# A change to a kernel

A Trainium2 kernel in raw Bass. Each change is traced through the code before it is run; then its result is given, and at the end why.

## The inputs

From the reference program:

~~~python
kernel_name = 'mk_xattn_seq_d4_seqx_r8_4c3444'
~~~

The reference program's inputs, by name, type and shape:

~~~text
x: float32 [8, 128, 256]
ctx_2048: float32 [8, 128, 256]
mask_BxS2_ik0: int32 [8, 128]
mask_BxS2_bf1: bool [8, 128]
mask_Bx1x2048_bf1: bool [8, 1, 256]
L0_xattn_Wqkv0: float32 [3072, 128]
L0_xattn_Wqkv1: float32 [3072, 128]
L0_xattn_Winj0: float32 [3072, 128]
L0_xattn_Winj1: float32 [3072, 128]
L0_xattn_Wo: float32 [128, 1024]
L0_xattn_bo: float32 [128]
L0_xattn_r_w_bias: float32 [16, 64]
L1_xattn_q_w: float32 [256, 256]
L1_xattn_q_b: float32 [256]
L1_xattn_kv_w: float32 [256, 512]
L1_xattn_kv_b: float32 [512]
L1_xattn_out_w: float32 [256, 256]
L1_xattn_out_b: float32 [256]
L1_xattn_postnorm_w: float32 [256]
L1_xattn_mlp_w1: float32 [256, 1024]
L1_xattn_mlp_b1: float32 [1024]
L1_xattn_mlp_w2: float32 [1024, 256]
L1_xattn_mlp_b2: float32 [256]
L2_xattn_ln1_w: float32 [256]
L2_xattn_ln1_b: float32 [256]
L2_xattn_q_w: float32 [256, 256]
L2_xattn_q_b: float32 [256]
L2_xattn_k_w: float32 [256, 256]
L2_xattn_k_b: float32 [256]
L2_xattn_v_w: float32 [256, 256]
L2_xattn_v_b: float32 [256]
L2_xattn_cproj_w: float32 [256, 256]
L2_xattn_cproj_b: float32 [256]
L2_xattn_ln2_w: float32 [256]
L2_xattn_ln2_b: float32 [256]
L2_xattn_fc_w: float32 [256, 1024]
L2_xattn_fc_b: float32 [1024]
L2_xattn_proj_w: float32 [1024, 256]
L2_xattn_proj_b: float32 [256]
L3_xattn_Wq: float32 [128, 128]
L3_xattn_bq: float32 [128]
L3_xattn_Wk: float32 [128, 128]
L3_xattn_bk: float32 [128]
L3_xattn_Wv: float32 [128, 128]
L3_xattn_bv: float32 [128]
~~~

## The kernel

This version passes the check below. Parts that the changes do not touch are left out, as marked.

~~~python
from contextlib import ExitStack
import concourse.bass as bass
from concourse import mybir
from concourse.alu_op_type import AluOpType as ALU
F32 = mybir.dt.float32
BF16 = mybir.dt.bfloat16
I32 = mybir.dt.int32
U8 = mybir.dt.uint8
ACT = mybir.ActivationFunctionType
AX_X = mybir.AxisListType.X
P = 128
B = 8
D = 256
NH = 16
HG = 4
NG = NH // HG
# ... lines 17 to 28 left out
NROWS = sum(n for _, n in ROWS.values())
STEPS = {0: 4, 1: 2, 2: 1, 3: 4}
# ... lines 31 to 48 stand in the diff
        "q3", "qp3"]
LAST = [u for u in BODY if u not in PROJ]
# ... lines 51 to 57 left out
def build(nc, z_in, ctxT_in, ctx_in, mask1, mask2, mask3, w0, wo, w1qk, w1v, w1o, w1a, w1b,
          w2qkv, w2o, w2a, w2b, w3, cols_in, rows_in, ident_in, hmask_in, sel_in, out):
    with ExitStack() as stack:
        def sb(name, shape, dt=F32):
            return stack.enter_context(nc.sbuf_tensor(name, shape, dt))
        def ps(name):
# ... lines 64 to 70 stand in the diff
        W0 = sb("W0", [P, 6, 4, 512])
        WO = sb("WO", [P, 8, P])
        W1QK = sb("W1QK", [P, 2, 2, D])
        W1V = sb("W1V", [P, 2, D])
        W1O = sb("W1O", [P, NG, D])
        W2QKV = sb("W2QKV", [P, 3, 2, D])
        W2O = sb("W2O", [P, NG, D])
        WA = sb("WA", [P, 2, 1024])
        WB = sb("WB", [P, 8, D])
        W3 = sb("W3", [P, 3, P])
        cols = sb("cols", [P, NCOLS])
# ... lines 82 to 90 stand in the diff
        A0 = work[:, 0:8 * D].rearrange("p (c l) -> p c l", l=D)
        Q12 = work[:, 0:NH * P].rearrange("p (h l) -> p h l", l=P)
        Q3 = work[:].rearrange("p (h l) -> p h l", l=D)
        X, T, G = (work[:, 1024 * i:1024 * i + 1024] for i in range(3))
# ... lines 95 to 100 left out
        K0 = sb("K0", [P, 8, D])
        K0b = sb("K0b", [P, 2, 2, D], BF16)
# ... lines 103 to 109 stand in the diff
        nmT0 = sb("nmT0", [P, 2, D], BF16)
        U3 = sb("U3", [P, NG, D])
        x0, lat, junk, rec = (U3[:, i, :] for i in range(4))
# ... lines 113 to 123 left out
        junk3 = Ax[:, 0:2, :].rearrange("p g k -> p (g k)")
# ... lines 125 to 131 left out
        stat = sb("stat", [P, 16])
        gate = sb("gate", [P, 3])
        half = sb("half", [P, 1])
# ... lines 135 to 144 left out
        m3 = sb("m3", [P, D])
        xm = sb("xm", [P, D])
        xn = xm
        stat3 = sb("stat3", [P, 4])
        C3 = sb("C3", [P, 4, D])
        scratch = nc.dram_tensor("scratch", [P, NG, D], F32, kind="Internal").ap()
# ... lines 151 to 156 left out
        ld_w0 = [sem(f"ld_w0_{i}") for i in range(6)]
        (ld_proj, ld_cols, ld_par, ld_rows, ld_wo, ld_w1, ld_w2, ld_w3, ld_mlp, ld_ctx, ld_res, ld_msk, ld_c3,
         st_u3, st_out) = (sem(n) for n in (
             "ld_proj", "ld_cols", "ld_par", "ld_rows", "ld_wo", "ld_w1", "ld_w2", "ld_w3", "ld_mlp", "ld_ctx",
             "ld_res", "ld_msk", "ld_c3", "st_u3", "st_out"))
        const_p, const_v = sem("const_p"), sem("const_v")
        mx_full = [sem(f"mx_full{i}") for i in range(2)]
        gp_full = [sem(f"gp_full{i}") for i in range(2)]
# ... lines 165 to 170 stand in the diff
             "Q0", "Qb", "K0", "V0", "A0", "x0", "x0T", "var0", "pow0", "latT", "lat", "hT", "qs",
             "Qx", "K1", "K1b", "V1", "K2",
             "K2b", "V2", "K3", "K3b", "v3", "V3", "Ax", "U3"))
        (s_res1, s_res2, s_xa, s_ssq, s_var, s_pow, s_xb, s_oT, s_X, s_sq, s_T, s_th, s_G, s_x1, s_x3) = (
            sem("s_" + n) for n in ("res1", "res2", "xa", "ssq", "var", "pow", "xb", "oT", "X", "sq", "T", "th",
                                    "G", "x1", "x3"))
        (s_msk, s_xm, s_nst, s_ninv, s_xn, s_v, s_std, s_o3) = (
            sem("s_" + n) for n in ("msk", "xm", "nst", "ninv", "xn", "v", "std", "o3"))
        v_step, p_step, f_step, v_apart, p_apart, n_apart = (
            sem(n) for n in ("v_step", "p_step", "f_step", "v_apart", "p_apart", "n_apart"))
        def is_first(b):
            return isinstance(b, int) and b == 0
# ... lines 183 to 201 left out
        by_tile = {"x0": s_x0,  "qs": s_qs, "K1": s_K1, "V1": s_V1,
                   "xa": s_xa, "oT": s_oT, "X": s_X, "K2": s_K2, "x1": s_x1, "V2": s_V2, "K3": s_K3,
                   "v3": s_v3, "x3": s_x3, "Q0": s_Q0, "K0": s_K0, "V0": s_V0}
# ... lines 205 to 207 left out
        def mx_bank_taken(b, n):
            L, g, u = MX_UNITS[n - 2]
# ... lines 210 to 222 stand in the diff
        def wait(eng, s, value):
            if isinstance(value, int) and value <= 0:
                return
            eng.wait_ge(s, value)
        class Apart:
            def __init__(self, eng, scratch, s, per_batch):
                self.eng, self.scratch, self.s, self.per_batch = eng, scratch, s, per_batch
            def begin(self, b):
                self.b, self.n = b, 0
            def wait(self, *waits):
                for s, v in waits:
                    wait(self.eng, s, v)
                wait(self.eng, self.s, self.b * self.per_batch + self.n)
                self.eng.tensor_tensor(self.scratch, half[:], half[:], ALU.add).then_inc(self.s, 1)
                self.n += 1
            def end(self):
                assert self.n == self.per_batch, self.n
        class Chain:
            def __init__(self, eng, s, per_batch):
                self.eng, self.s, self.per_batch = eng, s, per_batch
            def begin(self, b):
                self.b, self.n = b, 0
            def step(self, instruction, apart=None):
                instruction.then_inc(self.s, 1)
                self.n += 1
                if apart is not None:
                    apart.wait((self.s, self.b * self.per_batch + self.n))
                else:
                    self.eng.wait_ge(self.s, self.b * self.per_batch + self.n)
            def end(self):
                assert self.n == self.per_batch, self.n
# ... lines 254 to 294 left out
        def _(sp):
# ... lines 296 to 319 left out
            def body(b):
# ... lines 321 to 346 left out
                for half in range(2):
# ... lines 348 to 351 left out
                    for q in range(3):
                        for g in (2 * half, 2 * half + 1):
                            src = scratch.rearrange("(s r) g i -> g s r i", r=32)[g][:, 8 * q:8 * q + 8, :]
# ... lines 355 to 359 left out
        def _(pe):
            def project(name, o, k):
                bank, n = o.at(name)
# ... lines 363 to 367 left out
                if name[0] in "qk":
                    for c in range(2):
                        piece, at = divmod((2 * i + c + (8 if name[0] == "k" else 0)) * P, 512)
                        pe.wait_ge(ld_w0[piece], 16)
                        for s in range(2):
                            dst = GP[bank][:, c * D + s * P:c * D + s * P + P]
# ... lines 374 to 384 left out
            def maxima_pass(b, L, Kb, mrow, ready):
# ... lines 386 to 394 left out
                def maxima_pair(g, u):
# ... lines 396 to 398 left out
                    for s in range(2):
                        for i in range(2):
                            half = slice(64 * i, 64 * i + 64)
# ... lines 402 to 406 left out
                def maxima(g, u):
                    n = MX_UNITS.index((L, g, u))
                    dst = MX[n % 2]
# ... lines 410 to 412 left out
                    if mrow is not None:
                        keys = mrow.shape[1]
                        pe.matmul(dst[:].rearrange("p (a k) -> p a k", k=keys), sel[:, 0, :],
                                  mrow.unsqueeze(1).to_broadcast([P, 512 // keys, keys]), start=True, stop=False,
                                  skip_group_check=True)
# ... lines 418 to 449 left out
            def attention0(b, o, make, between):
                def scores(k):
# ... lines 452 to 455 left out
                    for r in range(2):
                        half = slice(64 * r, 64 * r + 64)
                        wait(pe, p_ready, SC_N * b + n - 1 + r)
                        pe.matmul(SC[r][:].rearrange("p (a l) -> p a l", l=D), sel[half, i, :],
                                  nmT0[half, g % 2, :].unsqueeze(1).to_broadcast([64, 2, D]),
                                  start=True, stop=False, skip_group_check=True)
                    for kc in range(2):
                        for r in range(2):
                            half = slice(64 * r, 64 * r + 64)
                            mm = pe.matmul(SC[r][:, kc * D:kc * D + D], K0[half, k, kc * P:kc * P + P],
                                           Q0[half, k, :], start=False, stop=True, skip_group_check=True)
# ... lines 467 to 495 stand in the diff
                        mm.then_inc(gp_full[bank], 1)
                for k in range(8):
                    for unit in order_of_maxima(0)[k]:
                        make(*unit)
# ... lines 500 to 518 stand in the diff
                    n = SC_BASE[L] + g * steps + u
                    heads, kc, w = unit_heads(L, g, u)
                    wait(pe, p_ready, SC_N * b + n - 1)
                    if u == 0:
                        pe.wait_ge(nmT_ready, shifts(b, L, g))
                    for j, h in enumerate(heads):
                        dst = SC[n % 2][:, j * w:j * w + w]
# ... lines 526 to 530 left out
                def pv(g, u):
                    n = SC_BASE[L] + g * steps + u
                    heads, kc, w = unit_heads(L, g, u)
                    m = PV_BASE[L] + (g // 2 if L == 3 else g)
                    pe.wait_ge(p_ready, SC_N * b + n + 1)
                    if u == 0 and (L < 3 or g % 2 == 0):
                        wait(pe, *pv_bank_taken(b, m))
                    at = w * (g % 2) if L == 3 else 0
                    for j, h in enumerate(heads):
                        s = 32 * (h % HG)
                        dst, v = PV[m % 2][s:s + 32, at:at + w], V(h, kc)
# ... lines 542 to 563 left out
            def body(b):
# ... lines 565 to 569 left out
                def begin(name, *ready):
                    bank, n = o.at(name)
                    pe.wait_ge(*o.bank_taken(name))
                    for s, v in ready:
                        pe.wait_ge(s, v)
                    return GP[bank], gp_full[bank]
# ... lines 576 to 587 left out
                def slots_out(name, W, which):
                    g, full = begin(name)
                    for s in range(NG):
                        pe.wait_ge(s_Ax, 8 * b + 4 * which + s + 1)
# ... lines 592 to 601 left out
                def mlp_out(name, which):
                    g, full = begin(name)
                    for f in range(8):
                        if f % 4 == 0:
                            pe.wait_ge(s_G, 4 * b + 2 * which + f // 4 + 1)
                        mm = pe.matmul(g[:, 0:D], G[:, f * P:f * P + P], WB[:, f, :], start=(f == 0), stop=(f == 7))
                    mm.then_inc(full, 1)
                attention0(b, o, maxima0(b), lambda: fill("kp0"))
                wait(pe, *pv_bank_taken(b, 8))
                pe.wait_ge(s_x0, b + 1)
                for c in range(2):
                    mm = pe.transpose(PV[0][:, c * P:c * P + P], x0[:, c * P:c * P + P], ident[:])
                mm.then_inc(s_x0T, 1)
                fill("kp1", "kp2")
                heads_T("q1", W1QK[:, 0], lambda c: hT[:, c, P:D], P, (s_hT, b + 1), (ld_w1, 48))
                heads_T("k1", W1QK[:, 1], lambda c: hT[:, c, :], D, (ld_ctx, 32 * b + 32))
                def v1(name, kc):
                    g, full = begin(name)
                    for c in range(2):
                        mm = pe.matmul(g[:, 0:D], hT[:, c, kc * P:kc * P + P], W1V[:, c, :],
                                       start=(c == 0), stop=(c == 1))
                    mm.then_inc(full, 1)
                v1("v1", 1)
                def amid1():
                    wait(pe, *pv_bank_taken(b, 9))
                    for c in range(2):
                        mm = pe.transpose(PV[1][:, c * P:c * P + P], hT[:, c, P:D], ident[:])
                    mm.then_inc(s_latT, 1)
                    v1("v1c", 0)
# ... lines 631 to 633 left out
                attention(b, o, 1, make, lambda h: K1[:, h // 8, :], lambda h, n: Q12[:, h:h + n, :],
                          lambda h, kc: V1[:, kc, h, :], (s_V1, 2 * b + 2), amid=amid1)
# ... lines 636 to 677 left out
                attention(b, o, 3, make, lambda h: K3[:], lambda h, n: Q3[:, h % 12:h % 12 + n, :],
                          lambda h, kc: V3[:, kc, h, :],
                          (s_V3, b + 1), beside=beside, amid=lambda: fill("qp3"))
# ... lines 681 to 687 stand in the diff
            every_batch(body)
        @block.scalar
        def _(act):
            def take(o, name):
                bank, n = o.at(name)
                act.wait_ge(gp_full[bank], n + 1)
                return GP[bank]
            def project(name, o):
# ... lines 696 to 700 left out
                else:
                    s, w = divmod(i, 2)
                    act.activation(V0[:, s, w * 512:w * 512 + 512], g[:], ACT.Copy).then_inc(s_V0, 1)
            def shift_rows(b, L, g):
                n = MX_UNITS.index((L, g, "T"))
                w = D if L in (0, 3) else P
                act.wait_ge(mx_full[n % 2], b * (MX_N // 2) + n // 2 + 1)
# ... lines 708 to 714 left out
            def cast(b, L, g):
                j = 4 * L + g - 2
                k, j = (b - 1, j + 16) if j < 0 else (b, j)
                wait(act, mx_done, SC_N * k + SC_BASE[j // 4] + (j % 4 + 1) * STEPS[j // 4])
                dst = Qb[:, g % 2]
                if L == 0:
# ... lines 721 to 723 left out
                    dst, src = Qb[:, g % 2, 0:2, :], Q0[:, 2 * g:2 * g + 2, :]
                elif L == 3:
                    act.wait_ge(s_Qx, 11 * b + 8 + g)
                    src = Q3[:, HG * (g % 3):HG * (g % 3) + HG, :]
                else:
                    act.wait_ge(s_Qx, 11 * b + 4 * (L - 1) + g + 1)
                    dst, src = Qb[:, g % 2, :, 0:P], Q12[:, HG * g:HG * g + HG, :]
# ... lines 731 to 737 stand in the diff
                            shift_rows(b, 0, g)
                    if k == 0:
                        cast(b, 0, 2)
                    for n in (2 * k, 2 * k + 1):
# ... lines 742 to 751 stand in the diff
                    kc = unit_heads(L, *divmod(n, steps))[1]
# ... lines 753 to 760 stand in the diff
                if L in (1, 2):
# ... lines 762 to 800 left out
            def body(b):
# ... lines 802 to 848 left out
                def squares():
                    act.wait_ge(s_v3, b + 1)
                    act.activation(V3[:, :, :, 8:16], V3[:, :, :, 0:8], ACT.Square).then_inc(s_V3, 1)
                mlp(b, 1, lambda: None, lambda: (squares(), keys_bf16(K3[:], K3b[:], s_K3, s_K3b)))
                fill("vp3")
                def sums(i):
                    act.wait_ge(pv_done, SC_N * b + SC_BASE[3] + 8 * i + 8)
                    wait(act, st_u3, 32 * b)
                    act.activation(U3[:, 2 * i:2 * i + 2, :].rearrange("p g i -> p (g i)"), PV[(PV_BASE[3] + i) % 2][:],
                                   ACT.Copy).then_inc(s_U3, 1)
                act.wait_ge(s_qs, 3 * b + 3)
                for h in range(HG):
                    act.activation(Q3[:, h, :], qs[:], ACT.Copy, scale=hmask[:, 8 + h:9 + h])
                def after(n):
                    if n == 10:
                        sums(0)
                    if n in (8, 12, 14) and not is_last(b):
# ... lines 866 to 888 stand in the diff
                dve.wait_ge(gp_full[bank], n + 1)
                return GP[bank]
# ... lines 891 to 896 left out
            def maxima(b, L, g, u):
# ... lines 898 to 901 left out
                if L == 0:
                    for v in (u, u + 1):
                        n = MX_UNITS.index((0, g, v))
                        dve.wait_ge(mx_full[n % 2], b * (MX_N // 2) + n // 2 + 1)
# ... lines 906 to 911 left out
                dve.wait_ge(mx_full[n % 2], b * (MX_N // 2) + n // 2 + 1)
                if halves == 2:
                    dst, a = nm[:, g % 2, :, u], 2
                elif L == 2:
                    dst, a = nm[:, g // 2, g % 2, :], HG
                else:
                    a = HG // steps
                    dst = nm[:, g % 2, 0, a * u:a * u + a]
                dve.tensor_reduce(dst, MX[n % 2][:].rearrange("p (a k) -> p a k", a=a), AX_X, ALU.max,
                                  negate=True).then_inc(mx_done, 1)
            def attention0(b):
# ... lines 923 to 934 stand in the diff
                        amid()
# ... lines 936 to 938 left out
                for n in range(NG * STEPS[L]):
                    for unit in order_of_maxima(L)[n]:
# ... lines 941 to 956 stand in the diff
                dve.tensor_tensor(Ax[:, g, :], bank, den, ALU.mult).then_inc(s_Ax, 1)
            def queries(b, o, L, bias):
                g = take(o, f"q{L}")
                n = bias[2] - bias[1]
                dst, src = (t[:, 0:D].rearrange("p (c k) -> p c k", c=n) for t in (qs, g))
                dve.tensor_tensor(dst, src, colrange(*bias).unsqueeze(2).to_broadcast([P, n, D // n]), ALU.add)\
# ... lines 963 to 976 left out
            def mlp(b, o, names, bias, which):
                for i, name in enumerate(names):
                    g = take(o, name)
                    h = slice(512 * i, 512 * i + 512)
                    dve.tensor_tensor(X[:, h].rearrange("p (f k) -> p f k", k=P),
                                      g[:].rearrange("p (f k) -> p f k", k=P),
                                      colrange(bias, 4 * i, 4 * i + 4).unsqueeze(2).to_broadcast([P, 4, P]),
                                      ALU.add).then_inc(s_X, 1)
                for i in range(2):
                    h = slice(512 * i, 512 * i + 512)
                    dve.wait_ge(s_sq, 4 * b + 2 * which + i + 1)
                    dve.scalar_tensor_tensor(out=T[:, h], in0=T[:, h], scalar=1.0, in1=X[:, h], op0=ALU.add,
                                             op1=ALU.mult).then_inc(s_T, 1)
                for i in range(2):
                    h = slice(512 * i, 512 * i + 512)
                    dve.wait_ge(s_th, 4 * b + 2 * which + i + 1)
                    dve.scalar_tensor_tensor(out=G[:, h], in0=T[:, h], scalar=1.0, in1=X[:, h], op0=ALU.add,
                                             op1=ALU.mult).then_inc(s_G, 1)
            def layer_norm(b, src, ready, k, meanwhile=lambda: None):
                dve.wait_ge(*ready)
                chain.step(dve.bn_stats(stat[:, 8:14], src[:]), apart)
                chain.step(dve.bn_aggr(stat[:, 14:16], stat[:, 8:14]))
                dve.tensor_scalar(stat[:, 1:2], stat[:, 15:16], 1e-5, None, ALU.add).then_inc(s_var, 1)
                meanwhile()
                dve.wait_ge(s_pow, 3 * b + k)
# ... lines 1002 to 1022 stand in the diff
                apart.begin(b)
# ... lines 1024 to 1027 left out
                def v1(name, kc):
                    g = take(o, name)
# ... lines 1030 to 1037 stand in the diff
                                         op1=ALU.add).then_inc(s_x0, 1)
                dve.wait_ge(s_x0T, b + 1)
                g = PV[0]
# ... lines 1041 to 1046 left out
                dve.tensor_scalar(stat0[:, 16:18], stat0[:, 13:16:2], 1e-5, None, ALU.add).then_inc(s_var0, 1)
# ... lines 1048 to 1051 left out
                ins.then_inc(s_hT, 1)
# ... lines 1053 to 1061 left out
                dve.tensor_tensor(xa[:], g[:, 0:D], res1[:], ALU.add).then_inc(s_xa, 1)
                dve.wait_ge(s_ssq, b + 1)
                dve.tensor_scalar(stat[:, 1:2], stat[:, 0:1], 1.0 / D, 1e-6, ALU.mult, ALU.add).then_inc(s_var, 1)
                dve.wait_ge(s_pow, 3 * b + 1)
                dve.wait_ge(s_xa, 2 * b + 1)
# ... lines 1067 to 1074 stand in the diff
                                         op1=ALU.add).then_inc(s_x1, 1)
                def meanwhile():
                    g = take(o, "v2")
                    dve.tensor_tensor(V2[:, :, 0:16], g[:, 0:D].rearrange("p (h d) -> p h d", d=16),
                                      row("vb2").rearrange("p (h d) -> p h d", d=16), ALU.add).then_inc(s_V2, 1)
# ... lines 1080 to 1086 left out
                dve.tensor_tensor(xa[:], g[:, 0:D], res1[:], ALU.add).then_inc(s_xa, 1)
                layer_norm(b, xa, (s_xa, 2 * b + 2), 3)
                g = take(o, "v3")
                dve.tensor_tensor(V3[:, :, :, 0:8], g[:, 0:D].rearrange("p (c h d) -> p c h d", c=2, d=8),
                                  row("bv").rearrange("p (h d) -> p h d", d=8).unsqueeze(1)
                                  .to_broadcast([P, 2, NH, 8]), ALU.add).then_inc(s_v3, 1)
# ... lines 1093 to 1095 left out
                dve.scalar_tensor_tensor(out=x3[:], in0=g[:, 0:D], scalar=0.5, in1=res2[:], op0=ALU.mult,
                                         op1=ALU.add).then_inc(s_x3, 1)
                queries(b, o, 3, ("bq", 0, 1))
                dve.wait_ge(mx_done, SC_N * b + SC_BASE[2] + 3 * STEPS[2])
                for h in (0, 2):
                    block3(b, Qb[:, 0, h:h + 2], h).then_inc(s_Qb, 1)
                def steps3(n):
# ... lines 1103 to 1108 left out
                    if n == 3:
                        dve.wait_ge(sc_full, SC_N * b + SC_BASE[3] + 4)
                        block3(b, Q3[:, 0:HG, :], 3 * HG).then_inc(s_Qx, 1)
                    if not is_last(b):
# ... lines 1113 to 1120 stand in the diff
            dve.memset(nmT[:], 0.0)
            dve.memset(V1[:], 1.0)
# ... lines 1123 to 1130 left out
            for unit in early_maxima(None):
                maxima(0, 0, *unit)
# ... lines 1133 to 1144 stand in the diff
            def norm3(b):
                norm.begin(b)
                norm_apart.begin(b)
                pool.wait_ge(s_ninv, b + 1)
                norm.step(pool.tensor_tensor(stat3[:, 0:1], stat[:, 4:5], stat[:, 7:8], ALU.mult))
# ... lines 1150 to 1152 left out
                norm.step(pool.tensor_scalar(stat3[:, 1:2], stat3[:, 1:2], 0.0, 1e-5, ALU.max, ALU.add))
                norm.step(pool.tensor_tensor(stat3[:, 1:2], stat3[:, 1:2], half[:], ALU.pow), norm_apart)
                norm.step(pool.tensor_scalar(xn[:], xm[:], stat3[:, 0:1], stat3[:, 1:2], ALU.subtract, ALU.mult))
                pool.tensor_tensor(xn[:], xn[:], m3[:], ALU.mult).then_inc(s_xn, 1)
                norm.end()
# ... lines 1158 to 1171 stand in the diff
                        (b3row[0:1, :], m3row[0:1, :], NEG), (bcol[:, 0:1], m1col[:], NEG / 16),
                        (bcol[:, 2:3], m2col[:], NEG / 4), (bcol[:, 3:5], m3col[:], NEG * 8.0 ** -0.5)):
                    pool.tensor_scalar(dst, src, 0.0, value, ALU.is_equal, ALU.mult).then_inc(s_msk, 1)
                pool.wait_ge(s_var0, b + 1)
                pool.tensor_tensor(stat0[:, 18:20], stat0[:, 16:18], half[:].to_broadcast([P, 2]), ALU.pow)\
                    .then_inc(s_pow0, 1)
                pool.wait_ge(s_lat, b + 1)
                pool.tensor_tensor(res1[:], lat, row("ob1"), ALU.add).then_inc(s_res1, 1)
                pool.tensor_tensor(res2[:], lat, row("b2"), ALU.add).then_inc(s_res2, 1)
# ... lines 1181 to 1186 stand in the diff
                apart.wait((s_o3, b))
                pool.tensor_scalar(m3[:], m3row[:], 0.0, None, ALU.add).then_inc(s_msk, 1)
                power(b, 3)
                pool.tensor_tensor(res2[:], xa[:], row("pb"), ALU.add).then_inc(s_res2, 1)
                pool.wait_ge(s_x3, b + 1)
                pool.wait_ge(s_msk, N_MSK * (b + 1))
                pool.tensor_tensor(xm[:], x3[:], m3[:], ALU.mult).then_inc(s_xm, 1)
                apart.end()
            pool.memset(b1row[:], 0.0)
            pool.memset(b2row[:], 0.0)
# ... lines 1197 to 1211 stand in the diff
    return ident, hmask.astype(np.float32), sel
def kernel(**inputs):
    import numpy as np
# ... lines 1215 to 1237 left out
    ident, hmask, sel = launch_constants(np)
# ... lines 1239 to 1263 left out
~~~

## The check

Each version is built for the chip and then run in the instruction-level simulator with its race detector on. The run must end, and the outputs must be finite and agree with the reference within bounds. A version can fail by a data race, a semaphore race, a deadlock, NaN or inf, wrong values, a read of memory that it has not written, or a refusal by the build. The simulator fills memory that was never written with NaN and refuses most reads of bytes that still belong to an earlier tile.

## Change 1, to the kernel above

~~~diff
--- before.py
+++ after.py
@@ -31,18 +31,22 @@
 SC_BASE = {0: 0, 1: 16, 2: 24, 3: 28}
 SC_N = 44
 LAG = {1: 1, 2: 1, 3: 1}
-PV_BASE = {0: 0, 1: 10, 2: 14, 3: 18}
-PV_N = 20
-MX_UNITS = [(L, g, u) for L in (0, 1) for g in range(NG) for u in [*range(STEPS[L]), "T"]]
+PV_BASE = {0: 0, 1: 8, 2: 12, 3: 16}
+PV_N = 18
+PV0_AT = {0: 0, 1: 1, 2: 3, 3: 4}
+DEN_AT = {0: 2, 1: 5}
+MX_UNITS = [(0, g, u) for g in range(NG) for u in [*range(STEPS[0]), "T"]]
+MX_UNITS += [(0, m, u) for m in range(4) for u in ("B0", "B1")]
+MX_UNITS += [(1, g, u) for g in range(NG) for u in [*range(STEPS[1]), "T"]]
 MX_UNITS += [(2, 0, 0), (2, 1, 0), (2, 0, "T"), (2, 2, 0), (2, 3, 0), (2, 2, "T")]
 MX_UNITS += [(3, g, u) for g in range(NG) for u in [*range(STEPS[3]), "T"]]
 MX_N = len(MX_UNITS)
 SHIFTS = [(L, g) for L, g, u in MX_UNITS if u == "T"]
 SHIFT_N = len(SHIFTS)
 N_MSK = 7
-V_STEPS = 8 + 2 + 8 * 2 + 4
+V_STEPS = 2 + 8 * 2 + 4
 P_STEPS = 7
-F_STEPS = 7
+F_STEPS = 6
 PROJ = [f"qp{i}" for i in range(4)] + [f"kp{i}" for i in range(4)] + [f"vp{i}" for i in range(4)]
 BODY = ["wo", "kp0", "kp1", "kp2", "q1", "k1", "v1", "v1c", "qp0", "o1", "vp0", "oT", "vp1", "m0", "m1", "k2",
         "qp1", "w2", "kp3", "v2", "yT", "vp2", "q2", "qp2", "o2", "k3", "yT2", "v3", "n0", "n1", "vp3", "w4",
@@ -64,7 +68,8 @@
             return stack.enter_context(nc.psum_tensor(name, [P, 512], F32))
         def sem(name):
             return stack.enter_context(nc.semaphore(name))
-        MX = [ps(f"MX{i}") for i in range(2)]
+        MXP = stack.enter_context(nc.psum_tensor("MX", [P, 2, 512], F32))
+        MX = [MXP[:, i, :] for i in range(2)]
         SC = [ps(f"SC{i}") for i in range(2)]
         PV = [ps(f"PV{i}") for i in range(2)]
         GP = [ps(f"GP{i}") for i in range(2)]
@@ -82,9 +87,10 @@
         rows = sb("rows", [P, NROWS])
         ident = sb("ident", [P, P])
         identb = sb("identb", [P, P], BF16)
-        hmask = sb("hmask", [P, 8 + 16])
+        hmask = sb("hmask", [P, 8 + 16 + 128])
+        spread = hmask[:, 24:152].rearrange("p (i c) -> p i c", i=2)
         sel = sb("sel", [P, 2 * HG, P], BF16)
-        ones = sb("ones", [P, 64])
+        sums2 = sb("sums2", [P, 2, 32])
         stat0 = sb("stat0", [P, 20])
         work = sb("work", [P, 3 * HG * D])
         sel32 = work[:, 0:2 * HG * P].rearrange("p (h k) -> p h k", k=P)
@@ -103,7 +109,7 @@
         Qb = sb("Qb", [P, 2, HG, D], BF16)
         V0 = sb("V0", [P, 2, 1024])
         Pr = sb("Pr", [P, 4, 512])
-        Psum = sb("Psum", [P, 2, 512])
+        Psum = sb("Psum", [P, 4, 512])
         nm = sb("nm", [P, 2, 2, HG], BF16)
         nmT = sb("nmT", [P, 2, D], BF16)
         nm0 = sb("nm0", [P, 2, 2, P], BF16)
@@ -165,6 +171,7 @@
         sc_full, pv_done, den_done = sem("sc_full"), sem("pv_done"), sem("den_done")
         mx_done, nmT_ready, p_ready, ps_ready = (
             sem(n) for n in ("mx_done", "nmT_ready", "p_ready", "ps_ready"))
+        s_U0, s_R0, s_c3 = sem("s_U0"), sem("s_R0"), sem("s_c3")
         (s_Q0, s_Qb, s_K0, s_V0, s_A0, s_x0, s_x0T, s_var0, s_pow0, s_latT, s_lat, s_hT, s_qs,
          s_Qx, s_K1, s_K1b, s_V1, s_K2,
          s_K2b, s_V2, s_K3, s_K3b, s_v3, s_V3, s_Ax, s_U3) = (sem("s_" + n) for n in (
@@ -210,13 +217,19 @@
             k = b - 1 if n < 2 else b
             if u == "T":
                 return nmT_ready, SHIFT_N * k + SHIFTS.index((L, g)) + 1
+            if u in ("B0", "B1"):
+                return s_A0, 4 * k + g + 1
             return mx_done, SC_N * k + SC_BASE[L] + g * STEPS[L] + u + 1
         def pv_bank_taken(b, m):
             k, m = (b - 1, m + PV_N - 2) if m < 2 else (b, m - 2)
-            if m < 8:
-                return s_A0, 8 * k + m + 1
+            for i in range(4):
+                if m == PV0_AT[i]:
+                    return s_U0, 4 * k + i + 1
+            for i in range(2):
+                if m == DEN_AT[i]:
+                    return s_R0, 2 * k + i + 1
             if m < PV_BASE[1]:
-                return (s_hT, k + 1) if m == 8 else (s_lat, k + 1)
+                return (s_hT, k + 1) if m == 6 else (s_lat, k + 1)
             if m < PV_BASE[3]:
                 return s_Ax, 8 * k + m - PV_BASE[1] + 1
             return s_U3, 2 * k + m - PV_BASE[3] + 1
@@ -467,29 +480,53 @@
                             if kc == 1:
                                 mm.then_inc(sc_full, 1)
                 def pv(k):
+                    m, i = divmod(k, 2)
+                    bank = PV[PV0_AT[m] % 2]
                     pe.wait_ge(p_ready, SC_N * b + 2 * k + 2)
-                    wait(pe, *pv_bank_taken(b, k))
+                    if i == 0:
+                        wait(pe, *pv_bank_taken(b, PV0_AT[m]))
                     for kc in range(2):
                         for j in range(2):
                             h = 2 * k + j
-                            mm = pe.matmul(PV[k % 2][64 * j:64 * j + 64, 0:D], V0[:, kc, h * 64:h * 64 + 64],
+                            mm = pe.matmul(bank[64 * j:64 * j + 64, i * D:i * D + D], V0[:, kc, h * 64:h * 64 + 64],
                                            Pr[:, h % 4, kc * D:kc * D + D], start=(kc == 0), stop=(kc == 1),
                                            skip_group_check=True)
                             if kc == 1:
                                 mm.then_inc(pv_done, 1)
-                def denominator(c):
-                    pe.wait_ge(ps_ready, 8 * b + c + 1)
-                    for j in range(2):
-                        mm = pe.matmul(PV[c % 2][64 * j:64 * j + 64, D:2 * D], ones[:],
-                                       Psum[:, c % 2, j * D:j * D + D], start=True, stop=True,
-                                       skip_group_check=True)
+                def denominators(m):
+                    half, i = divmod(m, 2)
+                    bank = PV[DEN_AT[half] % 2]
+                    if i == 0:
+                        wait(pe, *pv_bank_taken(b, DEN_AT[half]))
+                    pe.wait_ge(ps_ready, 7 * b + min(2 * m + 2, 7))
+                    for j in range(4):
+                        dst = bank[32 * j:32 * j + 32, 0:D]
+                        if m == 3 and j >= 2:
+                            for kc in range(2):
+                                mm = pe.matmul(dst, sums2[:, i, :], Pr[:, j, kc * D:kc * D + D],
+                                               start=(i == 0), stop=True, skip_group_check=True)
+                        else:
+                            mm = pe.matmul(dst, sums2[:, i, :],
+                                           Psum[:, (2 * m + j // 2) % 4, j % 2 * D:j % 2 * D + D],
+                                           start=(i == 0), stop=True, skip_group_check=True)
                     mm.then_inc(den_done, 1)
+                def spread_out(m):
+                    n = MX_UNITS.index((0, m, "B0"))
+                    for i in range(2):
+                        wait(pe, *mx_bank_taken(b, n + i))
+                    pe.wait_ge(s_R0, 2 * b + m // 2 + 1)
+                    for j in range(4):
+                        mm = pe.matmul(MX[j // 2][64 * (j % 2):64 * (j % 2) + 64, 0:D],
+                                       spread[32 * j:32 * j + 32, m % 2, :], rec[32 * j:32 * j + 32, :],
+                                       start=True, stop=True, skip_group_check=True)
+                        if j % 2:
+                            mm.then_inc(mx_full[j // 2], 1)
                 def out_chunk(c):
                     bank, n = o.at("wo")
                     if c == 0:
                         pe.wait_ge(*o.bank_taken("wo"))
                         pe.wait_ge(ld_wo, 16)
-                    pe.wait_ge(s_A0, 8 * b + c + 1)
+                    pe.wait_ge(s_A0, 4 * b + c // 2 + 1)
                     mm = pe.matmul(GP[bank][:, 0:D], WO[:, c, :], A0[:, c, :], start=(c == 0), stop=(c == 7),
                                    skip_group_check=True)
                     if c == 7:
@@ -500,19 +537,23 @@
                     scores(k)
                     if k == 1:
                         pe.wait_ge(s_V0, 4 * b + 4)
+                    if k in (3, 7):
+                        denominators(k // 2 - 1)
                     if k >= 1:
                         pv(k - 1)
-                    if k >= 2:
-                        denominator(k - 2)
-                    if k >= 3:
-                        out_chunk(k - 3)
+                    if k == 4:
+                        denominators(1)
+                    if k >= 6:
+                        spread_out(k - 6)
                 pv(7)
-                denominator(6)
-                out_chunk(5)
-                denominator(7)
-                out_chunk(6)
+                denominators(3)
+                for c in range(4):
+                    out_chunk(c)
                 between()
-                out_chunk(7)
+                for m in (2, 3):
+                    spread_out(m)
+                for c in range(4, 8):
+                    out_chunk(c)
             def attention(b, o, L, make, K, Qf, V, v_ready, beside=None, amid=None):
                 steps = STEPS[L]
                 def scores(g, u):
@@ -681,7 +722,7 @@
             for name in PROJ:
                 project(name, prologue, 0)
             pe.wait_ge(const_v, 2)
-            pe.wait_ge(const_p, 1)
+            pe.wait_ge(const_p, 3)
             pe.wait_ge(ld_par, 48)
             for unit in early_maxima(None):
                 maxima0(0)(*unit)
@@ -731,7 +772,16 @@
                 act.activation(dst, src, ACT.Copy).then_inc(s_Qb, 1)
             def early(b):
                 return [lambda: cast(b, 0, 0), lambda: cast(b, 0, 1), lambda: shift_rows(b, 0, 0)]
+            def moments3(b):
+                act.wait_ge(s_xm, b + 1)
+                for i, (src, func) in enumerate(((xm, ACT.Copy), (xm, ACT.Square), (m3, ACT.Copy))):
+                    act.activation(junk3, src[:], func, accum_out=stat[:, 4 + i:5 + i]).then_inc(s_nst, 1)
+                    act.wait_ge(s_nst, 3 * b + i + 1)
             def attention0(b):
+                def evacuate(m):
+                    act.wait_ge(pv_done, SC_N * b + 4 * m + 4)
+                    act.activation(A0[:, 2 * m:2 * m + 2, :].rearrange("p c l -> p (c l)"), PV[PV0_AT[m] % 2][:],
+                                   ACT.Copy).then_inc(s_U0, 1)
                 for k in range(8):
                     for g, u in order_of_maxima(0)[k]:
                         if u == "T":
@@ -742,10 +792,15 @@
                         act.wait_ge(sc_full, SC_N * b + n + 1)
                         wait(act, pv_done, SC_N * b + n - 3)
                         if n >= 4:
-                            act.wait_ge(ps_ready, 8 * b + (n - 4) // 2 + 1)
+                            act.wait_ge(ps_ready, 7 * b + (n - 4) // 2 + 1)
                         act.activation(Pr[:, n % 4, :], SC[n % 2][:], ACT.Exp, scale=0.125).then_inc(p_ready, 1)
+                    if k == 0 and not is_first(b):
+                        moments3(b - 1)
                     if k == 1:
                         cast(b, 0, 3)
+                    if k in (2, 4, 6):
+                        evacuate(k // 2 - 1)
+                evacuate(3)
             def attention(b, L, scale, after=None, amid=None, filling=None):
                 steps = STEPS[L]
                 def exp(n):
@@ -753,8 +808,8 @@
                     n += SC_BASE[L]
                     act.wait_ge(sc_full, SC_N * b + n + 1)
                     wait(act, pv_done, SC_N * b + n - 3)
-                    if 4 <= n < 20:
-                        act.wait_ge(ps_ready, 8 * b + (n - 4) // 2 + 1)
+                    if n in (16, 17):
+                        act.wait_ge(ps_ready, 7 * b + 7)
                     bias = {1: bcol[:, kc:kc + 1], 2: bcol[:, 2:3], 3: bcol[:, 3 + kc:4 + kc]}[L]
                     act.activation(Pr[:, n % 4, :], SC[n % 2][:], ACT.Exp, bias=bias, scale=scale)\
                         .then_inc(p_ready, 1)
@@ -866,23 +921,19 @@
                         early(b + 1)[(8, 12, 14).index(n)]()
                 attention(b, 3, 8.0 ** -0.5, after)
                 sums(1)
-                act.wait_ge(s_xm, b + 1)
-                for i, (src, func) in enumerate(((xm, ACT.Copy), (xm, ACT.Square), (m3, ACT.Copy))):
-                    act.activation(junk3, src[:], func, accum_out=stat[:, 4 + i:5 + i]).then_inc(s_nst, 1)
-                    act.wait_ge(s_nst, 3 * b + i + 1)
             for name in PROJ[4:]:
                 project(name, prologue)
             act.wait_ge(const_v, 2)
-            act.wait_ge(const_p, 1)
+            act.wait_ge(const_p, 3)
             act.wait_ge(ld_cols, 16)
             for step in early(0):
                 step()
             every_batch(body)
+            moments3(B - 1)
             std3(B - 1)
         @block.vector
         def _(dve):
             chain = Chain(dve, v_step, V_STEPS)
-            ending = Chain(dve, f_step, F_STEPS)
             apart = Apart(dve, gate[:, 1:2], v_apart, 11)
             def take(o, name):
                 bank, n = o.at(name)
@@ -923,12 +974,16 @@
                 for k in range(8):
                     for unit in order_of_maxima(0)[k]:
                         maxima(b, 0, *unit)
-                    if k == 2:
+                    if k == 3 and not is_first(b):
+                        end3(b - 1)
+                    if k == 5:
                         wait(dve, st_u3, 32 * b)
-                    if k >= 2:
-                        quotient0(b, k - 2)
-                    if k == 5 and not is_first(b):
-                        end3(b - 1)
+                        reciprocals0(b, 0)
+                    if k >= 6:
+                        quotient0(b, k - 6)
+                reciprocals0(b, 1)
+                quotient0(b, 2)
+                quotient0(b, 3)
             def attention(b, L, after_step=None, amid=lambda: None):
                 for g, u in order_of_maxima(L)[-1]:
                     if (g, u) == (0, "T"):
@@ -941,16 +996,23 @@
                         maxima(b, L, *unit)
                     if after_step:
                         after_step(n)
-            def quotient0(b, c):
-                dve.wait_ge(den_done, 8 * b + c + 1)
-                wait(dve, s_Ax, 8 * b) if c == 0 else dve.wait_ge(s_A0, 8 * b + c)
-                chain.step(dve.reciprocal(rec, PV[c % 2][:, D:2 * D]))
-                dve.tensor_tensor(A0[:, c, :], PV[c % 2][:, 0:D], rec, ALU.mult).then_inc(s_A0, 1)
+            def reciprocals0(b, half):
+                dve.wait_ge(den_done, 4 * b + 2 * half + 2)
+                if half:
+                    dve.wait_ge(s_A0, 4 * b + 2)
+                dve.reciprocal(rec, PV[DEN_AT[half] % 2][:, 0:D]).then_inc(s_R0, 1)
+            def quotient0(b, m):
+                n = MX_UNITS.index((0, m, "B0"))
+                for i in range(2):
+                    dve.wait_ge(mx_full[i], b * (MX_N // 2) + n // 2 + 1)
+                dve.wait_ge(s_U0, 4 * b + m + 1)
+                dve.tensor_tensor(A0[:, 2 * m:2 * m + 2, :], MXP[:, :, 0:D], A0[:, 2 * m:2 * m + 2, :], ALU.mult)\
+                    .then_inc(s_A0, 1)
             def quotient(b, L, g):
                 bank = PV[(PV_BASE[L] + g) % 2][:, 0:P]
                 used = NG * (L - 1) + g
                 den = rec[:, g % 2 * P:g % 2 * P + P]
-                apart.wait((s_Ax, 8 * b + used - 1) if used > 1 else (s_A0, 8 * b + 8),
+                apart.wait((s_Ax, 8 * b + used - 1) if used > 1 else (s_A0, 4 * b + 4),
                            (pv_done, SC_N * b + SC_BASE[L] + (g + 1) * STEPS[L]))
                 chain.step(dve.stream_shuffle(den, bank, [16 + r % 16 for r in range(32)]))
                 chain.step(dve.reciprocal(den, den))
@@ -1002,21 +1064,10 @@
                 dve.tensor_scalar(xb[:], src[:], stat[:, 14:15], stat[:, 2:3], ALU.subtract, ALU.mult)\
                     .then_inc(s_xb, 1)
             def end3(b):
-                ending.begin(b)
+                dve.wait_ge(s_nst, 3 * b + 3)
+                dve.reciprocal(stat[:, 7:8], stat[:, 6:7]).then_inc(s_ninv, 1)
                 dve.wait_ge(ld_c3, 16 * 3 * NG * (b + 1))
-                ending.step(dve.reciprocal(C3[:, 2, :], C3[:, 2, :]))
-                ending.step(dve.tensor_tensor(C3[:, 0, :], C3[:, 0, :], C3[:, 2, :], ALU.mult))
-                ending.step(dve.tensor_tensor(C3[:, 1, :], C3[:, 1, :], C3[:, 2, :], ALU.mult))
-                ending.step(dve.tensor_tensor(C3[:, 2, :], C3[:, 0, :], C3[:, 0, :], ALU.mult))
-                ending.step(dve.tensor_tensor(C3[:, 1, :], C3[:, 1, :], C3[:, 2, :], ALU.subtract))
-                dve.tensor_scalar(C3[:, 1, :], C3[:, 1, :], 0.0, None, ALU.max).then_inc(s_v, 1)
-            def output3(b):
-                dve.wait_ge(s_std, b + 1)
-                dve.wait_ge(s_xn, b + 1)
-                ending.step(dve.tensor_tensor(C3[:, 3, :], C3[:, 3, :], xn[:], ALU.mult))
-                ending.step(dve.tensor_tensor(C3[:, 3, :], C3[:, 3, :], C3[:, 0, :], ALU.add))
-                dve.tensor_tensor(C3[:, 3, :], C3[:, 3, :], m3[:], ALU.mult).then_inc(s_o3, 1)
-                ending.end()
+                dve.reciprocal(C3[:, 2, :], C3[:, 2, :]).then_inc(s_c3, 1)
             def body(b):
                 o = order_of(b)
                 chain.begin(b)
@@ -1030,8 +1081,6 @@
                     dve.tensor_tensor(V1[:, kc, :, 0:16], g[:, 0:D].rearrange("p (h d) -> p h d", d=16),
                                       row("vb1").rearrange("p (h d) -> p h d", d=16), ALU.add).then_inc(s_V1, 1)
                 attention0(b)
-                for c in (6, 7):
-                    quotient0(b, c)
                 dve.wait_ge(ld_res, 16 * b + 16)
                 g = take(o, "wo")
                 dve.scalar_tensor_tensor(out=x0, in0=g[:, 0:D], scalar=col("bo"), in1=zR[:], op0=ALU.add,
@@ -1067,8 +1116,6 @@
                 dve.tensor_scalar(xb[:], xa[:], stat[:, 2:3], None, ALU.mult).then_inc(s_xb, 1)
                 mlp(b, o, ("m0", "m1"), "b1", 0)
                 fill("qp1")
-                if not is_first(b):
-                    output3(b - 1)
                 g = take(o, "w2")
                 dve.wait_ge(s_res2, 2 * b + 1)
                 dve.scalar_tensor_tensor(out=x1[:], in0=g[:, 0:D], scalar=0.5, in1=res2[:], op0=ALU.mult,
@@ -1113,8 +1160,6 @@
                         for unit in early_maxima(n):
                             maxima(b + 1, 0, *unit)
                 attention(b, 3, steps3)
-                dve.wait_ge(s_nst, 3 * b + 3)
-                dve.reciprocal(stat[:, 7:8], stat[:, 6:7]).then_inc(s_ninv, 1)
                 chain.end()
                 apart.end()
             dve.memset(nm0[:], 0.0)
@@ -1133,12 +1178,27 @@
             dve.wait_ge(ld_rows, 16)
             every_batch(body)
             end3(B - 1)
-            output3(B - 1)
         @block.gpsimd
         def _(pool):
             apart = Apart(pool, gate[:, 0:1], p_apart, 2)
             norm = Chain(pool, p_step, P_STEPS)
             norm_apart = Apart(pool, gate[:, 2:3], n_apart, 2)
+            ending = Chain(pool, f_step, F_STEPS)
+            def end3(b):
+                ending.begin(b)
+                pool.wait_ge(s_c3, b + 1)
+                ending.step(pool.tensor_tensor(C3[:, 0, :], C3[:, 0, :], C3[:, 2, :], ALU.mult))
+                ending.step(pool.tensor_tensor(C3[:, 1, :], C3[:, 1, :], C3[:, 2, :], ALU.mult))
+                ending.step(pool.tensor_tensor(C3[:, 2, :], C3[:, 0, :], C3[:, 0, :], ALU.mult))
+                ending.step(pool.tensor_tensor(C3[:, 1, :], C3[:, 1, :], C3[:, 2, :], ALU.subtract))
+                pool.tensor_scalar(C3[:, 1, :], C3[:, 1, :], 0.0, None, ALU.max).then_inc(s_v, 1)
+            def output3(b):
+                pool.wait_ge(s_std, b + 1)
+                pool.wait_ge(s_xn, b + 1)
+                ending.step(pool.tensor_tensor(C3[:, 3, :], C3[:, 3, :], xn[:], ALU.mult))
+                ending.step(pool.tensor_tensor(C3[:, 3, :], C3[:, 3, :], C3[:, 0, :], ALU.add))
+                pool.tensor_tensor(C3[:, 3, :], C3[:, 3, :], m3[:], ALU.mult).then_inc(s_o3, 1)
+                ending.end()
             def power(b, k):
                 pool.wait_ge(s_var, 3 * b + k)
                 pool.tensor_tensor(stat[:, 2:3], stat[:, 1:2], half[:], ALU.pow).then_inc(s_pow, 1)
@@ -1158,14 +1218,16 @@
                 norm_apart.end()
             def body(b):
                 apart.begin(b)
-                for c in range(8):
+                for c in range(7):
                     n = 2 * c
                     pool.wait_ge(p_ready, SC_N * b + n + 2)
-                    wait(pool, den_done, 8 * b + c - 1)
+                    wait(pool, den_done, 4 * b + max(c // 2 - 1, 0))
                     two = Pr[:, n % 4:n % 4 + 2, :]
-                    pool.tensor_tensor(Psum[:, c % 2, :].rearrange("p (a l) -> p a l", l=D), two[:, :, 0:D],
+                    pool.tensor_tensor(Psum[:, c % 4, :].rearrange("p (a l) -> p a l", l=D), two[:, :, 0:D],
                                        two[:, :, D:2 * D], ALU.add)\
                         .then_inc(ps_ready, 1)
+                if not is_first(b):
+                    end3(b - 1)
                 apart.wait((ld_msk, 112 * b + 112))
                 for dst, src, value in (
                         (b1row[0:1, 0:P], m1row[0:1, :], NEG), (b2row[0:1, :], m2row[0:1, :], NEG),
@@ -1181,6 +1243,8 @@
                 if not is_first(b):
                     norm3(b - 1)
                 power(b, 1)
+                if not is_first(b):
+                    output3(b - 1)
                 power(b, 2)
                 pool.wait_ge(s_x1, b + 1)
                 pool.tensor_tensor(res1[:], x1[:], row("cb"), ALU.add).then_inc(s_res1, 1)
@@ -1197,15 +1261,22 @@
             pool.memset(b3row[:], 0.0)
             pool.memset(bcol[:], 0.0)
             pool.memset(half[:], -0.5)
-            pool.memset(ones[:], 1.0).then_inc(const_p, 1)
+            pool.memset(sums2[:], 0.0).then_inc(const_p, 1)
             pool.wait_ge(const_p, 1)
+            for i in range(2):
+                pool.memset(sums2[:, i, i::2], 1.0).then_inc(const_p, 1)
+            pool.wait_ge(const_p, 3)
             pool.wait_ge(ld_rows, 16)
             every_batch(body)
             norm3(B - 1)
+            end3(B - 1)
+            output3(B - 1)
 def launch_constants(np):
     ident = np.eye(P, dtype=np.float32)
     p = np.arange(P)
-    hmask = np.concatenate([p[:, None] // 16 == np.arange(8)[None], p[:, None] // 8 == np.arange(16)[None]], axis=1)
+    spread = [np.repeat(p[:, None] % 32 == i, 64, axis=1) for i in range(2)]
+    hmask = np.concatenate([p[:, None] // 16 == np.arange(8)[None], p[:, None] // 8 == np.arange(16)[None], *spread],
+                           axis=1)
     sel = np.zeros((P, 2 * HG, P), np.float32)
     for h in range(2 * HG):
         sel[h, h] = sel[64 + h, h] = 1.0
~~~

### Trace

1. The hunks, in order.
- Constants: PV_BASE[1..3] go from 10, 14, 18 to 8, 12, 16 and PV_N from 20 to 18. PV0_AT and DEN_AT are new, eight B units enter MX_UNITS, and V_STEPS and F_STEPS shrink.
- PSUM: MX becomes two views of one [P,2,512] tensor.
- SBUF: hmask gains 128 columns (`spread`), `ones` becomes `sums2` [P,2,32], and Psum has 4 slots.
- Semaphores s_U0, s_R0 and s_c3 are new. `mx_bank_taken` and `pv_bank_taken` are rewritten.
- PE attention0: pv pairs two chunks per bank; `denominators`, `spread_out` and the out_chunk order are new. const_p is now waited to 3.
- ACT: moments3 moves into attention0, evacuate is new, and ps_ready counts 7 per batch.
- DVE: reciprocals0 and the new quotient0; end3 is reduced to two reciprocals; output3 leaves.
- Pool: end3 and output3 arrive, 7 Psum sums, and strided sums2 memsets.
- Host: the spread columns.

2. sums2: does PE read it before it is complete? Pool zeroes it (const_p 1), waits for 1, writes `sums2[:, i, i::2]` twice (2, 3), and PE has `pe.wait_ge(const_p, 3)`. Closed.

3. Psum and Pr. Pool c=4 reuses slot 0 and waits den_done 4b+1, after denominators(0) read slots 0 and 1. c=6 reuses slot 2 and waits 4b+2, after denominators(1). denominators(3) reads chunk 6 in slot 2, and for j=2,3 reads Pr[:,2] and Pr[:,3], heads 14 and 15, which `pv(7)` already awaited (p_ready 16). Could ACT overwrite Pr[2] at n=18 too early? It waits sc_full 19, incremented by a PE matmul later in program order than denominators(3); the Trainium skill's TensorE page has matmuls complete in order. Closed.

4. Denominator accumulation. m even has start=True per 32-partition quadrant, and m odd has start=False with `sums2[:,1]`. Row 32j+r gets an even-m sum for even r and an odd-m sum for odd r. Zero columns add 0. The four starts clear separate quadrants, by the Trainium skill's PSUM page. spread selects rows with p%32 == i, so head 4m+j reaches bank j//2, partitions 64*(j%2), matching A0[:, 2m:2m+2]. The j=0 and j=1 matmuls use different row tiles in one bank but different quadrants, which that page reports as not colliding. Closed.

5. PV banks in attention0, b=0. Uses are: 0 pv pair 0 (PV[0]), 1 pair 1 (PV[1]), 2 den half 0 (PV[0]), 3 pair 2 (PV[1]), 4 pair 3 (PV[0]), 5 den half 1 (PV[1]).
- den(0) at k=3 waits use 0: s_U0 1, from evacuate(0) at ACT k=2 after pv_done 4.
- pv(4) waits use 1: s_U0 2, from evacuate(1) after pv_done 8.
- pv(6) at k=7 waits use 2: s_R0 1, from DVE k=5 after den_done 2.
- den(2) at k=7 waits use 3: s_U0 3, after pv_done 12, all issued by k=6.

No cycle here.

6. MX B units. Layer 0 has 20 units, so (0,m,"B0") sits at 20+2m, an even index, bank 0. spread_out(0) waits the units at 18 and 19, the last layer-0 maxima and shift. Their place in `order_of_maxima` is left out. spread_out(1) waits s_A0 1 from quotient0(0). reciprocals0(1) waits s_A0 2 before it overwrites rec, which follows spread_out(1) through mx_full. spread_out(2) waits s_R0 2, which needs den_done 4; denominators(3) precedes it on PE. out_chunk(0..3) need s_A0 1 and 2. All advance.

7. Uses 6 and 7, the two transposes. The new `pv_bank_taken` has `return (s_hT, k + 1) if m == 6 else (s_lat, k + 1)`, so x0's transpose is now use 6 and the latT transpose use 7. Do their waits follow the numbering? PE's body has
`wait(pe, *pv_bank_taken(b, 8))`
`pe.wait_ge(s_x0, b + 1)`
`mm = pe.transpose(PV[0][...], x0[...], ident[:])`
`mm.then_inc(s_x0T, 1)`
and amid1 has `wait(pe, *pv_bank_taken(b, 9))`. These sit between the hunk ending at old 518 / new 559 and the one at old 681 / new 722. Both offsets are +41 and no hunk lies between, so the literals 8 and 9 stay.

8. Evaluate `pv_bank_taken(0, 8)` afterwards. m=8 is not below 2, so k=0, m=6. PV0_AT values are 0, 1, 3, 4 and DEN_AT values 2, 5: no match. 6 < PV_BASE[1] = 8, and m == 6 gives (s_hT, 1). Before the change the same call gave (s_A0, 7), the quotient that had freed PV[0]; the 8 was then the use's own number.

9. Who raises s_hT to 1? DVE's body has `dve.wait_ge(s_x0T, b + 1)`, then `g = PV[0]`, the statistics, and after them `ins.then_inc(s_hT, 1)`. Could another increment satisfy PE? Readers use `(s_hT, b + 1)`, one increment per batch, and that printed increment lies behind the s_x0T wait on the same queue. s_x0T is incremented only by the PE transpose behind the s_hT wait. So PE waits for s_hT ≥ 1, DVE waits for s_x0T ≥ 1, and each increment sits behind the other wait. This holds in batch 0 with no dependence on timing; `wait` skips only values ≤ 0 and the value is 1.

10. The companion, `pv_bank_taken(b, 9)`, gives m=7, hence (s_lat, b+1). Whether s_lat depends on latT would repeat the cycle: PE issues `mm.then_inc(s_latT, 1)` behind that wait. The lat lines are left out, and the first cycle is enough.

11. Remaining places. DVE quotient0 has one PSUM input (MXP) and one SBUF input, which is legal. ACT moments3(b-1) waits s_xm; DVE end3 waits s_nst 3b+3, raised in ACT k=0, before ld_c3. Pool end3 waits s_c3 and acts on C3 only after it. After the last batch, Pool runs norm3, end3, output3, while ACT's moments3 precedes std3, and DVE's end3 supplies s_ninv and s_c3: consistent. SBUF grows by 4096+512 bytes per partition (sums2 and ones are both 256); the total cannot be formed from the printed lines.

12. Weighing. Bank use inside attention0, the denominators and the Pool reuse all close. The renumbering leaves the literal 8 in PE's body, so the x0 transpose waits on the semaphore that its own consumer raises. Nothing in the printed code fails earlier, and the stop is certain on every schedule in batch 0. The forecast is a deadlock with PE on s_hT and DVE on s_x0T.

Verdict before the run: it deadlocks (chance of passing: 3 in 100).

### Result

The version deadlocked.

~~~text
DeadlockException: Deadlock detected!
simulate(): machine quiescent with 29 timeline(s) still parked — deadlock:
  core 0 I-10566: parked on SemWait { wait: SyncWait { sync_type: semaphore, id: 143, ant_name: Some("s_x0T"), wait_mode: sem_ge_imm, wait_value: Some(1), wait_reg: None }, receive_overhead_ns: 7 }
  core 0 I-12962: parked on SemWait { wait: SyncWait { sync_type: semaphore, id: 144, ant_name: Some("s_var0"), wait_mode: sem_ge_imm, wait_value: Some(1), wait_reg: None }, receive_overhead_ns: 35 }
[cut]
~~~

## Trying a fix

Steps 7 to 10 found this fault. The printed park on `s_x0T` at 1 is DVE's batch 0 wait; `s_var0` at 1 is Pool's, downstream. The rest is cut. The two transposes need their new use numbers, 6 and 7, in `pv_bank_taken`; literals 8 and 9 are both mended.

~~~diff
--- before.py
+++ after.py
@@ -649,5 +649,5 @@
                     mm.then_inc(full, 1)
                 attention0(b, o, maxima0(b), lambda: fill("kp0"))
-                wait(pe, *pv_bank_taken(b, 8))
+                wait(pe, *pv_bank_taken(b, 6))
                 pe.wait_ge(s_x0, b + 1)
                 for c in range(2):
@@ -665,5 +665,5 @@
                 v1("v1", 1)
                 def amid1():
-                    wait(pe, *pv_bank_taken(b, 9))
+                    wait(pe, *pv_bank_taken(b, 7))
                     for c in range(2):
                         mm = pe.transpose(PV[1][:, c * P:c * P + P], hT[:, c, P:D], ident[:])
~~~

Use 6 now waits for `s_U0` at 4b+4, the evacuation of use 4 from PV[0]; use 7 waits for `s_R0` at 2b+2, the reciprocal that read use 5 in PV[1]. Neither depends on its own transpose. No space or increment count changes. The risk is a fault hidden until now in later layers or batches: Pool's `output3`, ACT's left-out `std3` place, or left-out waits around `C3`. The printed counts there agree, so a pass is likely. Chance of passing: 84 in 100.

The patched version passed the check.

The run confirms that arguments 6 and 7 let every batch finish without deadlock or race and with values in bounds; the patched version was not run on a chip. The patch cures the fault: each wait again follows its bank's last reader, and the change keeps all its parts. The second hunk was not tested alone. The forecast's doubts about `std3` and `C3` rest on left-out lines.

## Why change 1 failed

The rule comes from the code: a wait can never pass when an increment it needs can come only after it. Before the change, 8 was the x0 transpose's own number in `pv_bank_taken`, which gave `(s_A0, 7)` in batch 0, the quotient that had freed PV[0]. A chip would hang too; the Trainium skill's page on hangs lists unsatisfiable semaphore waits as a cause.

The trace in hindsight. The trace's forecast was right. Steps 7 to 9 decided it: the unchanged literals, `pv_bank_taken(0, 8)` recomputed, and the cycle.

Step 4 is false where it says of two row tiles in one bank "which that page reports as not colliding". The PSUM page's clean runs on different quadrants pair two different engines. For TensorE row tiles it quotes that they "are not able to access the same PSUM bank at the same time", and its measured error is for one bank × quadrant. The patched version keeps those `spread_out` matmuls, and its simulator pass settles nothing about them on a chip.

Step 10 rests on left-out lat lines; the repair changes that argument too, but whether it alone would deadlock was not run.

To carry over. When a change renumbers the uses of a rotating PSUM bank, find every call that passes a use number as a literal and recompute which semaphore it now returns. Then check that the semaphore and its count mark the end of the bank's previous use, and that the increment does not depend on the wait itself.
